# A change to a kernel

A Trainium2 kernel in raw Bass. Each change is traced through the code before it is run; then its result is given, and at the end why.

## The inputs

The reference program's inputs, by name, type and shape:

~~~text
x: float32 [4, 512, 128]
ctx_1024: float32 [4, 77, 128]
mask_1x1xSxS2_bk1: bool [1, 1, 512, 77]
g_xattn: float32 [2]
g_ffn: float32 [2]
L0_xattn_W_b: float32 [1, 128, 128]
L0_ffn_clip_x: float32 [1]
L0_ffn_clip_down: float32 [1]
L0_ffn_w_gate: float32 [352, 128]
L0_ffn_w_up: float32 [352, 128]
L0_ffn_w_down: float32 [128, 352]
L1_xattn_W_q: float32 [128, 128]
L1_xattn_W_k: float32 [128, 128]
L1_xattn_W_v: float32 [128, 128]
L1_xattn_W_o: float32 [128, 128]
L1_ffn_wqkv: float32 [24, 128]
L1_ffn_w1: float32 [8, 704, 128]
L1_ffn_w2: float32 [8, 128, 352]
~~~

## The kernel

This version passes the check below. Parts that the changes do not touch are left out, as marked.

~~~python
from contextlib import ExitStack
import numpy as np
import concourse.bass as bass
from concourse import mybir
F32, BF16, I8, I32, U32, U8 = (mybir.dt.float32, mybir.dt.bfloat16, mybir.dt.int8, mybir.dt.int32,
                               mybir.dt.uint32, mybir.dt.uint8)
ALU = mybir.AluOpType
ACT = mybir.ActivationFunctionType
AX = mybir.AxisListType
P = 128
EPS = 1e-5
QMAX = 127.0
# ... lines 13 to 15 left out
RSQRT_SEED = float(0x5F3759DF)
def flamingo_kernel(nc, x, ctx_rows, ctxT, mask, scal, wbT, w_gate, w_up, w_down,
                    wqT, wkT, wvT, woT, wqkvT, w1T, w2T, out):
    NB, S, D = x.shape
    KS = ctx_rows.shape[1]
    TB = S // P
    NT = NB * TB
    F = w_gate.shape[0]
    FC = [(c * P, min(P, F - c * P)) for c in range((F + P - 1) // P)]
    NF = len(FC)
    E = w1T.shape[0]
    H, DH = 16, 8
    HG = 32 // DH
    GC = HG * KS
    NG = H // HG
    HK = H * KS
    THIRD = (GC + 2) // 3
    HCH = [(g * GC + t * THIRD, min(THIRD, GC - t * THIRD)) for t in range(3) for g in range(NG)]
    HEADS = [(c0 // KS, (c0 + n - 1) // KS) for c0, n in HCH]
    NCH = len(HCH)
    HU = H // 2 * KS
    TOK = NB * S
    TILES_E = TOK // P
    NULL = E * TILES_E
# ... lines 40 to 45 stand in the diff
    KROWS = KM + KS
    HS = S // 2
    TR = NCH // NG
    NOWHERE = 2 * TOK
    tbl = nc.dram_tensor("expert_rows", ((NULL + 1) * P, ROW), F32, kind="Internal").ap()
    planes = nc.dram_tensor("expert_out", (2 * TOK, D), F32, kind="Internal").ap()
    ctx = ExitStack()
    with ctx:
        def sb(name, shape, dt=F32):
            return ctx.enter_context(nc.sbuf_tensor(name, shape, dt))
        def sem(name):
            return ctx.enter_context(nc.semaphore(name))
        duo = ctx.enter_context(nc.psum_tensor("duo", [P, 2, 512], F32))
# ... lines 59 to 67 stand in the diff
        ident = sb("ident", [P, P]); identb = sb("identb", [P, P], BF16)
        before = sb("before", [P, P], BF16); onesb = sb("onesb", [P, P], BF16); onesf = sb("onesf", [P, P])
        headof = sb("headof", [P, H]); tiny = sb("tiny", [P, 1]); headsel = sb("headsel", [P, HG])
        iota8 = sb("iota8", [P, TB, E])
        region = sb("region", [P, TB, E])
        tokid = sb("tokid", [P, 2, NT], I32)
# ... lines 74 to 80 stand in the diff
        winv = sb("winv", [P, 2 * NF + 1]); wq8 = sb("wq8", [P, 2 * NF, D], I8); wqb = sb("wqb", [P, 2 * NF, D], BF16)
        wguT = sb("wguT", [P, 2 * NF, P], BF16)
        wd = sb("wd", [P, F]); wd8 = sb("wd8", [P, F], I8); wdb = sb("wdb", [P, F], BF16)
        wdT = sb("wdT", [P, NF, P], BF16)
        wdrow = sb("wdrow", [P, P]); wdmul = sb("wdmul", [P, P])
        amx = sb("amx", [P, NB]); am1 = sb("am1", [P, 2]); amr = sb("amr", [1, 2])
        qs = sb("qs", [P, 2]); qi = sb("qi", [P, 2]); gus = sb("gus", [P, 2 * NF]); sdn = sb("sdn", [P, 1])
        h2T = sb("h2T", [P, NB, S]); h8 = sb("h8", [P, NB, S], I8); hb = sb("hb", [P, NB, S], BF16)
        sil = sb("sil", [P, 2, S]); amh = sb("amh", [P, NB, NF])
        NH = NB * NF * S
        space = sb("space", [P, max(NH + NH // 2 + NH // 4, 2 * NCH * S)])
        def part(at, words, pattern, dt=F32, **dims):
            v = space[:, at:at + words]
            return (v if dt == F32 else v.bitcast(dt)).rearrange(f"p ({pattern}) -> p {pattern}", **dims)
        hid = part(0, NH, "b c s", b=NB, c=NF)
        hidb = part(NH, NH // 2, "b c s", BF16, b=NB, c=NF)
        hid8 = part(NH + NH // 2, NH // 4, "b c s", I8, b=NB, c=NF)
# ... lines 98 to 111 stand in the diff
        LAP = NF * P - F
        F0 = [0, P, F - P]
        w1r = sb("w1r", [P, RING, 2 * F])
        w2_s = sb("w2_s", [P, E * NF * D])
        pay = sb("pay", [P, 2, 2, TB, ROW])
        mix = sb("mix", [P, TB, 3 * E]); qk = sb("qk", [P, TB, E, E]); qkm = sb("qkm", [P, TB, E])
        qks = sb("qks", [P, TB, E]); qkr = sb("qkr", [P, TB, E]); qkn = sb("qkn", [P, TB, E]); lg = sb("lg", [P, TB, E])
        top = sb("top", [P, TB, 8]); topi = sb("topi", [P, TB, 8], U32); topf = sb("topf", [P, TB, 2])
        oh = sb("oh", [P, 2, TB, E]); ohs = sb("ohs", [P, TB, E], BF16); prior = sb("prior", [P, NT + 1, E])
# ... lines 121 to 128 left out
        rowi = sb("rowi", [1, NTILE], I32); expi = sb("expi", [1, NTILE], I32)
        w2at = sb("w2at", [1, NTILE], I32)
# ... lines 131 to 133 left out
            used[0] += n
            names = "abcd"[:len(shape)]
            return part(used[0] - n, n, " ".join(names), **dict(zip(names, shape)))
        mpay, my, mhT = reuse(RING, ROW), reuse(RING, D), reuse(2, P)
# ... lines 138 to 153 stand in the diff
            sem(n) for n in ("am_ready", "amT_psum", "amr_ready", "amb_psum", "qscale_ready"))
        h8_ready, hb_ready, gu_psum, sil_ready, hid_ready = (
            sem(n) for n in ("h8_ready", "hb_ready", "gu_psum", "sil_ready", "hid_ready"))
        hid8_ready, hidb_ready, dn_psum, dn_ready = sem("hid8_ready"), sem("hidb_ready"), sem("dn_psum"), sem("dn_ready")
        q_psum, q_ready = sem("q_psum"), sem("q_ready")
        sC_psum, max_ready, split_ready, comb_psum, combT_ready, mneg_copied, pick_made = (
            sem(n) for n in ("sC_psum", "max_ready", "split_ready", "comb_psum", "combT_ready", "mneg_copied", "pick_made"))
        sT_psum, pT_ready, pv_psum, e_gate = sem("sT_psum"), sem("pT_ready"), sem("pv_psum"), sem("e_gate")
        ln_ready, rE_ready, oT_ready, wo_psum, xC_ready = (
            sem(n) for n in ("ln_ready", "rE_ready", "oT_ready", "wo_psum", "xC_ready"))
        mix_psum, qkm_ready, qke_ready, gd_ready, ge_ready, ohs_ready, rank_psum, slot_ready = (
            sem(n) for n in ("mix_psum", "qkm_ready", "qke_ready", "gd_ready", "ge_ready", "ohs_ready", "rank_psum", "slot_ready"))
        pay2_ready, mix_read, rank_read = sem("pay2_ready"), sem("mix_read"), sem("rank_read")
        blank_ready, tbl_blank, rows_sent = sem("blank_ready"), sem("tbl_blank"), [sem("rows_sent0"), sem("rows_sent1")]
        cnt_psum, turns_ready = sem("cnt_psum"), sem("turns_ready")
        e_load = [sem(f"e_load{i}") for i in range(RING)]
        e_scat = [sem(f"e_scat{i}") for i in range(RING)]
        e_hT_psum, e_hT, e_w1, e_sil, e_hid, e_w2, e_y = (
            sem(n) for n in ("e_hT_psum", "e_hT", "e_w1", "e_sil", "e_hid", "e_w2", "e_y"))
        lap_zero = sem("lap_zero")
        w1_load = [sem(f"w1_load{i}") for i in range(RING)]
        y_load = [sem("y_load0"), sem("y_load1")]
        out_ready, out_sent = sem("out_ready"), sem("out_sent")
# ... lines 177 to 186 left out
        quad_no = {q: n for n, q in enumerate(quads)}
        pairs = [wide[:, 0:2, :], wide[:, 2:4, :], duo[:]]
        def pair(kind, b, k, i):
            return pairs[(2 * quad_no[kind, b, k] + i) % 3]
        def emptied(place):
            kind, b, k = quads[place // 2]
            if kind == "max":
                return max_ready, 2 * (TB * b + k) + place % 2 + 1
# ... lines 195 to 200 stand in the diff
            return xs[:, b * TB:(b + 1) * TB, :]
# ... lines 202 to 213 stand in the diff
            sp.dma_start(wd[:], w_down).then_inc(ld_wb, 16)
            for t, w in ((wqT_s, wqT), (wkT_s, wkT), (wvT_s, wvT), (woT_s, woT), (wqkv_s, wqkvT)):
                sp.dma_start(t[:], w).then_inc(ld_wc, 16)
            sp.dma_start(msk[:], mask.rearrange("(j p) k -> p j k", p=P)).then_inc(ld_wc, 16)
            sp.wait_ge(va_ready, 1)
            sp.wait_ge(vblk_zero, 1)
            for c, (c0, n) in enumerate(HCH):
                for hd in range(HEADS[c][0], HEADS[c][1] + 1):
                    a, z = max(c0, hd * KS), min(c0 + n, (hd + 1) * KS)
                    l = hd % HG
                    sp.dma_start(vblk[a - c0:z - c0, c, :, l * DH:(l + 1) * DH],
                                 va[a - hd * KS:z - hd * KS, :, hd * DH:(hd + 1) * DH]).then_inc(vblk_ready, 16)
            w2v = w2_s[:].rearrange("p (e c d) -> p e c d", e=E, c=NF)
            for c, (f0, n) in enumerate(FC):
                sp.dma_start(w2v[P - n:P, :, c, :], w2T[:, f0:f0 + n, :].rearrange("e f d -> f e d")).then_inc(ld_exp, 16)
            def numbers(of, i, n, most):
                _, vs = nc.values_load_multi_w_load_instructions(
# ... lines 231 to 233 left out
            def load_w1(e, j):
                sp.dma_start(w1r[:, j, :], w1T[bass.ds(e, 1), :, :].rearrange("e d f -> d (e f)")).then_inc(w1_load[j], 16)
            def load_x(r, j):
                sp.dma_start(mpay[:, j, :], tbl[bass.ds(r, P), :]).then_inc(e_load[j], 16)
            sp.wait_ge(turns_ready, 1)
# ... lines 239 to 241 left out
            for k in range(2):
                sp.wait_ge(rows_sent[k], 16 * NT)
# ... lines 244 to 248 left out
            def next_loads(i, j, k, e, r):
                sp.wait_ge(e_w1, i - RING + 1)
                load_w1(e, j)
                sp.wait_ge(e_scat[j], 16 * k)
# ... lines 253 to 261 left out
            for j in range(RING):
                sp.wait_ge(e_scat[j], 16 * len(range(j, NTILE, RING)))
            for b in range(NB):
                if b >= 2:
                    sp.wait_ge(out_ready, b - 1)
                for k in range(2):
                    sp.dma_start(yb[:, b % 2, :, k, :], pl_v[k, b]).then_inc(y_load[b % 2], 16)
            for b in range(NB):
                sp.wait_ge(out_ready, b + 1)
                sp.dma_start(out_v[b], xb(b)).then_inc(out_sent, 16)
            sp.wait_ge(out_sent, 16 * NB)
        @block.gpsimd
        def _(pool):
            n_chain = [0]
            def link(ins):
                n_chain[0] += 1
                ins.then_inc(pool_chain, 1)
                pool.wait_ge(pool_chain, n_chain[0])
            link(pool.memset(ident[:], 0.0))
            link(pool.affine_select(out=ident[:], in_=ident[:], compare_op=ALU.not_equal, fill=1.0, base=0,
                                    pattern=[[-1, P]], channel_multiplier=1))
            pool.tensor_copy(identb[:], ident[:]).then_inc(ident_made, 1)
            pool.wait_ge(ident_made, 1)
            pool.memset(wgu[FC[-1][1]:, NF - 1::NF, :], 1.0).then_inc(pads_made, 1)
# ... lines 286 to 288 left out
            link(pool.affine_select(out=before[:], in_=onesf[:], compare_op=ALU.is_gt, fill=0.0, base=0,
                                    pattern=[[1, P]], channel_multiplier=-1))
            for t, p_, c_, n_ in ((headof, 1, -DH, H),):
                link(pool.memset(t[:], 1.0))
                link(pool.affine_select(out=t[:], in_=t[:], compare_op=ALU.is_ge, fill=0.0, base=0,
                                        pattern=[[c_, n_]], channel_multiplier=p_))
                link(pool.affine_select(out=t[:], in_=t[:], compare_op=ALU.is_ge, fill=0.0, base=DH - 1,
                                        pattern=[[-c_, n_]], channel_multiplier=-p_))
# ... lines 297 to 302 stand in the diff
                n = ((NULL + 1) // 3 + 2) // 3
# ... lines 304 to 348 stand in the diff
                pool.wait_ge(pay2_ready, b + 1)
                for j in range(TB):
                    for k in range(2):
                        t = b * TB + j
# ... lines 353 to 357 left out
            def scatter(i, j):
                pool.wait_ge(e_y, i + 1)
                pool.indirect_dma_start(planes, bass.IndirectOffsetOnAxis(ap=mpay[:, j, D:D + 1].bitcast(I32), axis=0),
# ... lines 361 to 363 left out
                scatter(i, i % RING)
        @block.scalar
        def _(act):
# ... lines 367 to 397 stand in the diff
                act.activation(hb[:, b, :], h8[:, b, :], ACT.Copy).then_inc(hb_ready, 1)
            for u in range(NB * NF):
                c, n = u % NF, FC[u % NF][1]
# ... lines 401 to 403 left out
                act.activation(sil[0:n, u % 2, :], wide[0:n, 2 * (u % 2), :], ACT.Silu, scale=gus[0:n, c:c + 1]).then_inc(sil_ready, 1)
            for b in range(NB):
                act.wait_ge(hid8_ready, b + 1)
                for c, (_, n) in enumerate(FC):
                    act.activation(hidb[0:n, b, c, :], hid8[0:n, b, c, :], ACT.Copy).then_inc(hidb_ready, 1)
            def copy_q(b):
                act.wait_ge(q_psum, b + 1)
                act.activation(qT[:, b, :], bank[1][:], ACT.Copy).then_inc(q_ready, 1)
# ... lines 412 to 414 left out
            def copy_comb(b):
                act.wait_ge(comb_psum, b + 1)
                act.activation(combT[0:KROWS, b % 2, :], bank[0][:].bitcast(BF16)[0:KROWS, 0:S], ACT.Copy).then_inc(combT_ready, 1)
            def expT(b, t, pair_no):
                if pair_no == 0:
                    act.wait_ge(sT_psum, TR * b + t + 1)
# ... lines 421 to 424 left out
                for i in range(2):
                    c = NG * t + 2 * pair_no + i
                    w = HCH[c][1]
                    act.activation(pT[0:w, (NCH * b + c) % (2 * NCH), :], pair("exp", b, t, pair_no)[0:w, i, :], ACT.Exp,
                                   scale=float(DH) ** -0.5).then_inc(pT_ready, 1)
            def recip(b, half):
# ... lines 431 to 434 left out
                act.activation(lnS[:, n % 2, :], obank(b, half)[:, HS:S], ACT.Ln, bias=tiny[:]).then_inc(ln_ready, 1)
                act.wait_ge(ln_ready, n + 1)
                act.activation(rE[:, n % 2, :], lnS[:, n % 2, :], ACT.Exp, scale=-1.0).then_inc(rE_ready, 1)
# ... lines 438 to 480 left out
            def e_copy_hT(i, p, buf=True):
# ... lines 482 to 484 left out
                act.activation(mhT[:, p, :], bank[3 * p][:, 0:P], ACT.Copy).then_inc(e_hT, 1)
# ... lines 486 to 506 left out
        def _(pe):
            def transpose_h(n, src):
                pe.wait_ge(h_ready, n + 1)
                if n >= 1:
                    pe.wait_ge(hT_ready, n)
                for j in range(TB):
# ... lines 513 to 539 stand in the diff
                    ins = pe.matmul(bank[3][:, j * P:(j + 1) * P], pTA[:, b % 2, j * P:(j + 1) * P], ctxr[:, b, :])
                ins.then_inc(oA_psum, 1)
            def weights_B():
                pe.wait_ge(wq_ready, 1)
                for c in range(2 * NF):
                    pe.transpose(wide[:, 1, :].bitcast(BF16)[:, c * P:(c + 1) * P], wqb[:, c, :], identb[:])
# ... lines 546 to 576 stand in the diff
                pe.transpose(bank[1][0:1, 320:320 + P], am1[:, k:k + 1], ident[:]).then_inc(amT_psum, 1)
                pe.wait_ge(amr_ready, k + 1)
                pe.matmul(bank[1][:, 448:449], onesf[0:1, :], amr[0:1, k:k + 1]).then_inc(amb_psum, 1)
            column_max(0)
            for u in range(NB * NF):
                b, c = divmod(u, NF)
                n = FC[c][1]
                if c == 0:
                    pe.wait_ge(hb_ready, b + 1)
                if u == 0:
                    pe.wait_ge(va_ready, 1)
                    pe.wait_ge(kT_ready, 1)
                if u >= 2:
                    pe.wait_ge(hid_ready, u - 1)
                pe.matmul(wide[0:n, 2 * (u % 2), :], wguT[:, c, 0:n], hb[:, b, :])
                pe.matmul(wide[0:n, 2 * (u % 2) + 1, :], wguT[:, NF + c, 0:n], hb[:, b, :]).then_inc(gu_psum, 1)
# ... lines 593 to 609 left out
            def query(b):
# ... lines 611 to 613 left out
                pe.matmul(bank[1][:], wqT_s[:], hT[:, b % 2, :]).then_inc(q_psum, 1)
# ... lines 615 to 766 left out
            def places(i, n):
                _, vs = nc.values_load_multi_w_load_instructions(
# ... lines 769 to 790 left out
            pe.wait_ge(ld_exp, 16 * NF)
            pe.wait_ge(lap_zero, 1)
# ... lines 793 to 815 left out
        def _(dve):
            n_chain = [0]
            def link(ins):
# ... lines 819 to 839 stand in the diff
                for k in range(3):
                    link(dve.tensor_tensor(t, y, y, ALU.mult))
# ... lines 842 to 849 stand in the diff
                    ins = dve.tensor_scalar(dst[:, j, :], xs[:, (n % NB) * TB + j, :],
                                            mv[:, n, j, 0:1], rstd[:, n, j:j + 1], ALU.subtract, ALU.mult)
                ins.then_inc(h_ready, 1)
# ... lines 853 to 867 stand in the diff
                link(dve.tensor_scalar(rA[:, b, :], rA[:, b, :], th[:, 0:1], None, ALU.mult))
            def A3(b):
                dve.wait_ge(oA_psum, b + 1)
                for j in range(TB):
                    t = b * TB + j
                    ins = dve.scalar_tensor_tensor(out=xs[:, t, :], in0=bank[3][:, j * P:(j + 1) * P], scalar=rA[:, b, j:j + 1],
                                                   in1=xs[:, t, :], op0=ALU.mult, op1=ALU.add)
                ins.then_inc(xA_ready, 1)
                dve.wait_ge(xA_ready, b + 1)
                stats(NB + b)
            def A4(b):
                normalise(NB + b, h[:, b % 2])
                link(dve.tensor_reduce(amx[:, b:b + 1], h[:, b % 2], AX.XY, ALU.max, apply_absolute_value=True))
            def weights_B():
                dve.wait_ge(ld_wb, 80)
                dve.wait_ge(pads_made, 1)
                dve.tensor_reduce(wam[:, 0:2 * NF], wgu[:], AX.X, ALU.max, apply_absolute_value=True)
# ... lines 885 to 937 stand in the diff
                dve.wait_ge(amT_psum, k + 1)
                dve.tensor_reduce(amr[0:1, k:k + 1], bank[1][0:1, 320:320 + P], AX.X, ALU.max).then_inc(amr_ready, 1)
                dve.wait_ge(amb_psum, k + 1)
                link(dve.tensor_scalar(qs[:, k:k + 1], bank[1][:, 448:449], sg[:, k:k + 1], 1.0 / QMAX, ALU.mult, ALU.mult))
                link(dve.reciprocal(qi[:, k:k + 1], qs[:, k:k + 1]))
            link(dve.tensor_scalar(sg[:], th[:, 4:6], 0.5, 0.5, ALU.mult, ALU.add))
# ... lines 944 to 946 left out
            for b in range(NB):
                dve.wait_ge(hT_ready, NB + b + 1)
                dve.tensor_scalar(h8[:, b, :], h2T[:, b, :], qi[:, 0:1], None, ALU.mult).then_inc(h8_ready, 1)
# ... lines 950 to 966 left out
            def max_of(b, j):
                dve.wait_ge(sC_psum, TB * b + j + 1)
                for i in range(2):
                    dve.tensor_reduce(mC[:, b % 2, j, i * 2 * HG:(i + 1) * 2 * HG].rearrange("p (g l) -> p g l", g=2),
                                      pair("max", b, j, i)[:, :, 0:GC].rearrange("p g (l k) -> p g l k", l=HG),
                                      AX.X, ALU.max).then_inc(max_ready, 1)
            for b in range(NB + 1):
                if b < NB:
                    dve.wait_ge(dn_psum, b + 1)
                    dve.tensor_tensor(dn[:, b % 2], bank[2 + b % 2][:].rearrange("p (j d) -> p j d", j=TB),
                                      wdmul[:, None, :].broadcast_to([P, TB, D]), ALU.mult).then_inc(dn_ready, 1)
# ... lines 978 to 1177 left out
~~~

## The check

Each version is built for the chip and then run in the instruction-level simulator with its race detector on. The run must end, and the outputs must be finite and agree with the reference within bounds. A version can fail by a data race, a semaphore race, a deadlock, NaN or inf, wrong values, a read of memory that it has not written, or a refusal by the build. The simulator fills memory that was never written with NaN and refuses most reads of bytes that still belong to an earlier tile.

## Change 1, to the kernel above

~~~diff
--- before.py
+++ after.py
@@ -40,6 +40,7 @@
     NTILE = (2 * TOK + E * (P - 1)) // P
     ROW = D + 4
     RING = 8
+    WARM = 6
     LOOPS = (NTILE - 4) // RING
     NPART = 3
     KM = NPART * H
@@ -59,9 +60,9 @@
         bank = [ctx.enter_context(nc.psum_tensor(f"bank{i}", [P, 512], F32)) for i in range(2)] + [duo[:, 0, :], duo[:, 1, :]]
         wide = ctx.enter_context(nc.psum_tensor("wide", [P, 4, 512], F32))
         xs = sb("xs", [P, NT, D])
-        st = sb("st", [P, 2, TB, 6])
+        st = sb("st", [P, NB, TB, 6])
         mv = sb("mv", [P, 4 * NB, TB, 2])
-        rv = sb("rv", [P, NB, TB]); rt = sb("rt", [P, NB, TB]); rvp = sb("rvp", [P, TB]); rtp = sb("rtp", [P, TB])
+        rv = sb("rv", [P, NB, TB]); rt = sb("rt", [P, NB, TB]); rvp = sb("rvp", [P, NB - 1, TB]); rtp = sb("rtp", [P, NB - 1, TB])
         rstd = sb("rstd", [P, 4 * NB, TB])
         h = sb("h", [P, 2, TB, D])
         hT = sb("hT", [P, 2, S])
@@ -74,7 +75,7 @@
         scl = sb("scl", [P, 6]); th = sb("th", [P, 6]); sg = sb("sg", [P, 2])
         wbT_s = sb("wbT_s", [P, P]); ctxT_s = sb("ctxT_s", [P, NB * KS]); ctxr = sb("ctxr", [KS, NB, D])
         mA = sb("mA", [P, NB * KS])
-        nmA = sb("nmA", [P, NB, TB]); pA = sb("pA", [P, 2, TB, KS])
+        nmA = sb("nmA", [P, NB, TB]); pA = sb("pA", [P, NB, TB, KS])
         sumA = sb("sumA", [P, NB, TB]); rA = sb("rA", [P, NB, TB])
         pTA = sb("pTA", [KS, 2, S])
         wgu = sb("wgu", [P, 2 * NF, D]); wam = sb("wam", [P, 2 * NF + 1]); wsc = sb("wsc", [P, 2 * NF + 1])
@@ -98,14 +99,14 @@
         pT = part(0, 2 * NCH * S, "c s", c=2 * NCH)
         dn = sb("dn", [P, 2, TB, D])
         wqT_s = sb("wqT_s", [P, P]); wkT_s = sb("wkT_s", [P, P]); wvT_s = sb("wvT_s", [P, P]); woT_s = sb("woT_s", [P, P])
-        kT = sb("kT", [P, NB * KS]); kblk = sb("kblk", [P, NB, GC])
+        kblk = sb("kblk", [P, NB, GC])
         va = sb("va", [KS, NB, D]); vblk = sb("vblk", [P, NCH, NB, HG * DH])
         msk = sb("msk", [P, TB, KS], U8); mneg = sb("mneg", [P, TB, KS], BF16)
         qT = h2T
         mC = sb("mC", [P, 2, TB, H]); mR = sb("mR", [P, TB, H])
         comb = sb("comb", [P, 2, TB, KROWS], BF16)
         combT = sb("combT", [P, 2, S], BF16)
-        pick = sb("pick", [P, H, KS], BF16)
+        pick = sb("pick", [P, H, KS], BF16); partof = sb("partof", [P, H])
         hones = sb("hones", [P, TR, HG * DH])
         lnS = sb("lnS", [P, 2, HS]); rE = sb("rE", [P, 2, HS]); rN = sb("rN", [P, 2, HS]); oT = sb("oT", [P, S])
         wqkv_s = sb("wqkv_s", [P, 3 * E])
@@ -138,16 +139,16 @@
         msil, mhidT = reuse(2, NF, P), reuse(2, NF, P)
         yb = reuse(2, TB, 2, D)
         ld_x = [sem(f"ld_x{b}") for b in range(NB)]
-        ld_ctx, ld_scal, ld_wb, ld_wc, ld_exp = sem("ld_ctx"), sem("ld_scal"), sem("ld_wb"), sem("ld_wc"), sem("ld_exp")
+        ld_ctx, ld_ctxr, ld_scal, ld_wb, ld_wc, ld_exp = sem("ld_ctx"), sem("ld_ctxr"), sem("ld_scal"), sem("ld_wb"), sem("ld_wc"), sem("ld_exp")
         ident_made, pads_made, consts_made = sem("ident_made"), sem("pads_made"), sem("consts_made")
         pool_chain, dve_chain, act_chain = sem("pool_chain"), sem("dve_chain"), sem("act_chain")
         stats_ready, rstd_ready, h_ready, hT_psum, hT_ready = (sem("stats_ready"), sem("rstd_ready"), sem("h_ready"),
                                                                sem("hT_psum"), sem("hT_ready"))
         gates_ready = sem("gates_ready")
         mA_psum, mA_ready = sem("mA_psum"), sem("mA_ready")
-        sA_psum, sA_sub, pA_ready, pTA_psum, pTA_ready, oA_psum, xA_ready = (
-            sem(n) for n in ("sA_psum", "sA_sub", "pA_ready", "pTA_psum", "pTA_ready", "oA_psum", "xA_ready"))
-        wq_ready, wT_psum, wT_ready, wdrow_psum = sem("wq_ready"), sem("wT_psum"), sem("wT_ready"), sem("wdrow_psum")
+        sA_psum, nmA_ready, pA_ready, pTA_psum, pTA_ready, oA_psum, xA_ready = (
+            sem(n) for n in ("sA_psum", "nmA_ready", "pA_ready", "pTA_psum", "pTA_ready", "oA_psum", "xA_ready"))
+        wq8_ready, wq_ready, wT_psum, wT_ready, wdrow_psum, hsel_ready = sem("wq8_ready"), sem("wq_ready"), sem("wT_psum"), sem("wT_ready"), sem("wdrow_psum"), sem("hsel_ready")
         kv_psum, kT_ready, va_ready, vblk_zero, vblk_ready, mneg_ready = (
             sem(n) for n in ("kv_psum", "kT_ready", "va_ready", "vblk_zero", "vblk_ready", "mneg_ready"))
         am_ready, amT_psum, amr_ready, amb_psum, qscale_ready = (
@@ -195,6 +196,9 @@
             return pT_ready, NG * (TR * b + k) + 2 * (place % 2 + 1)
         def obank(b, half):
             return bank[2] if b == NB - 1 and half else bank[1][:]
+        def sbank(b):
+            return wide[:, 3, :] if b % 2 else bank[1][:]
+        rsqrt_turns = [1] + [NB + b for b in range(NB - 1)] + list(range(2 * NB, 3 * NB + 2))
         def keys(t):
             return slice(THIRD * t, THIRD * t + HCH[NG * t][1])
         def xb(b):
@@ -202,12 +206,8 @@
         block = ctx.enter_context(nc.Block())
         @block.sync
         def _(sp):
-            sp.dma_start(wbT_s[:], wbT).then_inc(ld_ctx, 16)
-            sp.dma_start(ctxT_s[:], ctxT).then_inc(ld_ctx, 16)
             for b in range(NB):
                 sp.dma_start(xb(b), x_v[b]).then_inc(ld_x[b], 16)
-            sp.dma_start(scl[:], scal[None, :].broadcast_to([P, 6])).then_inc(ld_scal, 16)
-            sp.dma_start(ctxr[:], ctx_rows.rearrange("b k d -> k b d")).then_inc(ld_ctx, 16)
             for w, k in ((w_gate, 0), (w_up, NF)):
                 sp.dma_start(wgu[:, k:k + 2, :], w[0:2 * P, :].rearrange("(c p) d -> p c d", p=P)).then_inc(ld_wb, 16)
                 sp.dma_start(wgu[0:FC[-1][1], k + 2, :], w[2 * P:F, :]).then_inc(ld_wb, 16)
@@ -297,6 +297,38 @@
             link(pool.memset(tiny[:], TINY))
             pool.memset(onesb[:], 1.0).then_inc(consts_made, 1)
             pool.wait_ge(consts_made, 2)
+            pool.iota(iota8[:], [[0, TB], [1, E]], base=0, channel_multiplier=0, allow_small_or_imprecise_dtypes=True)
+            pool.iota(region[:], [[0, TB], [TILES_E * P, E]], base=0, channel_multiplier=0,
+                      allow_small_or_imprecise_dtypes=True)
+            pool.iota(tokid[:], [[TOK, 2], [P, NT]], base=0, channel_multiplier=1)
+            link(pool.memset(hones[:], 1.0))
+            hv = hones[:].rearrange("p t (l d) -> p t l d", l=HG)
+            link(pool.affine_select(out=hv, in_=hv, compare_op=ALU.is_ge, fill=0.0, base=0,
+                                    pattern=[[THIRD, TR], [-KS, HG], [0, DH]], channel_multiplier=1))
+            link(pool.affine_select(out=hv, in_=hv, compare_op=ALU.is_ge, fill=0.0, base=KS - 1,
+                                    pattern=[[-THIRD, TR], [KS, HG], [0, DH]], channel_multiplier=-1))
+            def rsqrt(n):
+                turn_ = rsqrt_turns.index(n) + 1
+                pool.wait_ge(stats_ready, turn_)
+                k = NB - 1 if n == 1 else 1
+                y, v, t = rstd[:, n:n + k, :], rvp[:, 0:k, :], rtp[:, 0:k, :]
+                link(pool.tensor_scalar(v, mv[:, n:n + k, :, 1], EPS, None, ALU.add))
+                link(pool.tensor_scalar(y.bitcast(I32), v.bitcast(I32), -0.5, RSQRT_SEED, ALU.mult, ALU.add))
+                for k in range(3):
+                    link(pool.tensor_tensor(t, y, y, ALU.mult))
+                    link(pool.tensor_tensor(t, t, v, ALU.mult))
+                    link(pool.tensor_scalar(t, t, -0.5, 1.5, ALU.mult, ALU.add))
+                    ins = pool.tensor_tensor(y, y, t, ALU.mult)
+                    if k < 2:
+                        link(ins)
+                ins.then_inc(rstd_ready, 1)
+                pool.wait_ge(rstd_ready, turn_)
+            for n in rsqrt_turns[0:NB]:
+                rsqrt(n)
+            link(pool.tensor_tensor(partof[:], ident[:, 0:H], ident[:, H:2 * H], ALU.add))
+            link(pool.tensor_tensor(partof[:], partof[:], ident[:, 2 * H:KM], ALU.add))
+            pool.tensor_tensor(pick[:], partof[:, :, None].broadcast_to([P, H, KS]),
+                               ident[:, None, KM:KROWS].broadcast_to([P, H, KS]), ALU.add).then_inc(pick_made, 1)
             link(pool.memset(blank[:], 0.0))
             link(pool.memset(blank[:, :, D:D + 1].bitcast(I32), NOWHERE))
             for k in range(3):
@@ -304,45 +336,13 @@
                 a, z = k * n, min((k + 1) * n, (NULL + 1) // 3)
                 pool.dma_start(tbl_v[:, a:z, :], blank[:].rearrange("p r c -> p (r c)")[:, None, :]
                                .broadcast_to([P, z - a, 3 * ROW])).then_inc(tbl_blank, 16)
-            pool.memset(vblk[:], 0.0).then_inc(vblk_zero, 1)
-            pool.memset(w2_s[0:LAP, :].rearrange("p (e c d) -> p e c d", e=E, c=NF)[:, :, NF - 1, :], 0.0).then_inc(lap_zero, 1)
-            pool.iota(iota8[:], [[0, TB], [1, E]], base=0, channel_multiplier=0, allow_small_or_imprecise_dtypes=True)
-            pool.iota(region[:], [[0, TB], [TILES_E * P, E]], base=0, channel_multiplier=0,
-                      allow_small_or_imprecise_dtypes=True)
-            pool.iota(tokid[:], [[TOK, 2], [P, NT]], base=0, channel_multiplier=1)
             pool.iota(turn[:], [[1, NTILE], [0, E]], base=0, channel_multiplier=0, allow_small_or_imprecise_dtypes=True)
             pool.memset(pay[:], 0.0)
             pool.memset(prior[:, 0, :], 0.0).then_inc(consts_made, 1)
-            def rsqrt(n):
-                pool.wait_ge(stats_ready, n - 2 * NB + 1)
-                y = rstd[:, n, :]
-                link(pool.tensor_scalar(rvp[:], mv[:, n, :, 1], EPS, None, ALU.add))
-                link(pool.tensor_scalar(y.bitcast(I32), rvp[:].bitcast(I32), -0.5, RSQRT_SEED, ALU.mult, ALU.add))
-                for k in range(3):
-                    link(pool.tensor_tensor(rtp[:], y, y, ALU.mult))
-                    link(pool.tensor_tensor(rtp[:], rtp[:], rvp[:], ALU.mult))
-                    link(pool.tensor_scalar(rtp[:], rtp[:], -0.5, 1.5, ALU.mult, ALU.add))
-                    ins = pool.tensor_tensor(y, y, rtp[:], ALU.mult)
-                    if k < 2:
-                        link(ins)
-                ins.then_inc(rstd_ready, 1)
-                pool.wait_ge(rstd_ready, n - 2 * NB + 1)
-            link(pool.memset(hones[:], 1.0))
-            hv = hones[:].rearrange("p t (l d) -> p t l d", l=HG)
-            link(pool.affine_select(out=hv, in_=hv, compare_op=ALU.is_ge, fill=0.0, base=0,
-                                    pattern=[[THIRD, TR], [-KS, HG], [0, DH]], channel_multiplier=1))
-            link(pool.affine_select(out=hv, in_=hv, compare_op=ALU.is_ge, fill=0.0, base=KS - 1,
-                                    pattern=[[-THIRD, TR], [KS, HG], [0, DH]], channel_multiplier=-1))
-            link(pool.memset(pick[:], 0.0))
-            for k in range(NPART):
-                link(pool.affine_select(out=pick[:], in_=pick[:], compare_op=ALU.not_equal, fill=1.0, base=k * H,
-                                        pattern=[[1, H], [0, KS]], channel_multiplier=-1))
-            pool.affine_select(out=pick[:], in_=pick[:], compare_op=ALU.not_equal, fill=1.0, base=KM,
-                               pattern=[[0, H], [1, KS]], channel_multiplier=-1).then_inc(pick_made, 1)
             pool.wait_ge(mneg_ready, 1)
             for k in range(2):
                 pool.tensor_copy(comb[:, k, :, KM:KROWS], mneg[:]).then_inc(mneg_copied, 1)
-            for n in range(2 * NB, 3 * NB + 2):
+            for n in rsqrt_turns[NB:]:
                 rsqrt(n)
             def send(b):
                 pool.wait_ge(slot_ready, b + 1)
@@ -367,31 +367,70 @@
             def copy_hT(n, dst):
                 act.wait_ge(hT_psum, n + 1)
                 act.activation(dst, bank[0][:], ACT.Copy).then_inc(hT_ready, 1)
+            act.dma_start(wbT_s[:], wbT).then_inc(ld_ctx, 16)
+            act.dma_start(ctxT_s[:], ctxT).then_inc(ld_ctx, 16)
+            act.dma_start(scl[:], scal[None, :].broadcast_to([P, 6])).then_inc(ld_scal, 16)
+            act.dma_start(ctxr[:], ctx_rows.rearrange("b k d -> k b d")).then_inc(ld_ctxr, 16)
+            act.wait_ge(ident_made, 1)
+            act.activation(vblk[:].rearrange("p c b d -> p c (b d)"), ident[:, None, :].broadcast_to([P, NCH, P]), ACT.Copy,
+                           scale=0.0).then_inc(vblk_zero, 1)
+            act.activation(w2_s[0:LAP, :].rearrange("p (e c d) -> p e c d", e=E, c=NF)[:, :, NF - 1, :],
+                           ident[0:LAP, None, :].broadcast_to([LAP, E, P]), ACT.Copy, scale=0.0).then_inc(lap_zero, 1)
             act.wait_ge(ld_scal, 16)
             act.activation(th[:, 0:4], scl[:, 0:4], ACT.Tanh).then_inc(act_chain, 1)
             act.activation(th[:, 4:6], scl[:, 4:6], ACT.Tanh, scale=0.5).then_inc(gates_ready, 1)
+            act.wait_ge(mA_psum, 1)
+            act.activation(mA[:], wide[:, 1, 0:NB * KS], ACT.Copy).then_inc(mA_ready, 1)
             def A0(b):
                 if b >= 2:
                     act.wait_ge(sA_psum, b - 1)
                 copy_hT(b, hT[:, b % 2, :])
             def A1(b):
-                act.wait_ge(sA_sub, b + 1)
-                act.activation(pA[:, b % 2], pA[:, b % 2], ACT.Exp).then_inc(pA_ready, 1)
+                act.wait_ge(nmA_ready, b + 1)
+                for j in range(TB):
+                    ins = act.activation(pA[:, b, j, :], sbank(b)[:, j * KS:(j + 1) * KS], ACT.Exp, bias=nmA[:, b, j:j + 1])
+                ins.then_inc(pA_ready, 1)
             def A2(b):
                 act.wait_ge(pTA_psum, b + 1)
                 if b >= 2:
                     act.wait_ge(oA_psum, b - 1)
                 act.activation(pTA[:, b % 2, :], bank[2][0:KS, :], ACT.Copy).then_inc(pTA_ready, 1)
-            for b in range(2):
-                A0(b)
-            for s in range(NB + 1):
-                if s < NB:
-                    A1(s)
-                if s + 2 < NB:
-                    A0(s + 2)
-                if 0 <= s - 1 < NB:
-                    A2(s - 1)
-            for b in range(NB):
+            def weights_B():
+                act.wait_ge(wq8_ready, 1)
+                act.activation(wqb[:], wq8[:], ACT.Copy)
+                act.activation(wdb[:], wd8[:], ACT.Copy).then_inc(wq_ready, 1)
+                act.wait_ge(wT_psum, 1)
+                act.wait_ge(wdrow_psum, 1)
+                act.activation(wguT[:].rearrange("p c f -> p (c f)"), wide[:, 1, :].bitcast(BF16)[:, 0:2 * NF * P], ACT.Copy)
+                for c, (_, n) in enumerate(FC):
+                    act.activation(wdT[0:n, c, :], wide[0:n, 2, :].bitcast(BF16)[:, c * P:(c + 1) * P], ACT.Copy)
+                act.activation(wdrow[:], wide[:, 2, 2 * P:3 * P], ACT.Copy).then_inc(wT_ready, 1)
+            def weights_C():
+                act.wait_ge(kv_psum, 1)
+                act.wait_ge(hsel_ready, 1)
+                for l in range(HG):
+                    ins = act.activation(kblk[:, :, l * KS:(l + 1) * KS], wide[:, 1, 0:NB * KS].rearrange("p (b k) -> p b k", b=NB),
+                                         ACT.Copy, scale=headsel[:, l:l + 1])
+                ins.then_inc(kT_ready, 1)
+                act.wait_ge(kv_psum, 2)
+                act.activation(va[:], wide[0:KS, 3, :].rearrange("p (b d) -> p b d", b=NB), ACT.Copy).then_inc(va_ready, 1)
+            A0(0)
+            A1(0)
+            A0(1)
+            A2(0)
+            A0(2)
+            A0(3)
+            A1(1)
+            A2(1)
+            A1(2)
+            A1(3)
+            weights_B()
+            A2(2)
+            copy_hT(NB, h2T[:, 0, :])
+            A2(3)
+            copy_hT(NB + 1, h2T[:, 1, :])
+            weights_C()
+            for b in range(2, NB):
                 copy_hT(NB + b, h2T[:, b, :])
             for b in range(NB):
                 act.wait_ge(h8_ready, b + 1)
@@ -513,27 +552,40 @@
                     ins = pe.transpose(bank[0][:, j * P:(j + 1) * P], src[:, j, :], ident[:])
                 ins.then_inc(hT_psum, 1)
             pe.wait_ge(ident_made, 1)
-            pe.wait_ge(ld_ctx, 48)
-            pe.matmul(wide[:, 0, 0:NB * KS], wbT_s[:], ctxT_s[:]).then_inc(mA_psum, 1)
+            def keep_warm(count):
+                for i in range(count):
+                    pe.matmul(wide[:, 0, 0:P], identb[:], identb[:])
+            keep_warm(24)
+            pe.wait_ge(ld_ctx, 32)
+            pe.matmul(wide[:, 1, 0:NB * KS], wbT_s[:], ctxT_s[:]).then_inc(mA_psum, 1)
+            keep_warm(24)
+            def A0(n):
+                keep_warm(WARM)
+                transpose_h(n, h[:, n % 2])
             def A1(b):
+                keep_warm(WARM)
                 pe.wait_ge(hT_ready, b + 1)
                 if b == 0:
                     pe.wait_ge(mA_ready, 1)
-                if b >= 1:
-                    pe.wait_ge(sA_sub, b)
-                for j in range(TB):
-                    ins = pe.matmul(bank[1][:, j * KS:(j + 1) * KS], hT[:, b % 2, j * P:(j + 1) * P],
+                if b >= 2:
+                    pe.wait_ge(pA_ready, b - 1)
+                for j in range(TB):
+                    ins = pe.matmul(sbank(b)[:, j * KS:(j + 1) * KS], hT[:, b % 2, j * P:(j + 1) * P],
                                     mA[:, b * KS:(b + 1) * KS])
                 ins.then_inc(sA_psum, 1)
             def A2(b):
+                keep_warm(WARM)
                 pe.wait_ge(pA_ready, b + 1)
                 if b >= 1:
                     pe.wait_ge(pTA_ready, b)
                 for j in range(TB):
-                    ins = pe.transpose(bank[2][0:KS, j * P:(j + 1) * P], pA[:, b % 2, j, :], ident[:])
+                    ins = pe.transpose(bank[2][0:KS, j * P:(j + 1) * P], pA[:, b, j, :], ident[:])
                 ins.then_inc(pTA_psum, 1)
             def A3(b):
+                keep_warm(WARM)
                 pe.wait_ge(pTA_ready, b + 1)
+                if b == 0:
+                    pe.wait_ge(ld_ctxr, 16)
                 if b >= 1:
                     pe.wait_ge(xA_ready, b)
                 for j in range(TB):
@@ -546,31 +598,37 @@
                 for c, (f0, n) in enumerate(FC):
                     ins = pe.transpose(wide[0:n, 2, :].bitcast(BF16)[:, c * P:(c + 1) * P], wdb[:, f0:f0 + n], identb[:])
                 ins.then_inc(wT_psum, 1)
-                pe.matmul(wide[:, 3, 0:P], wsc[:, 2 * NF:2 * NF + 1].broadcast_to([P, P]), ident[:]).then_inc(wdrow_psum, 1)
+                pe.matmul(wide[:, 2, 2 * P:3 * P], wsc[:, 2 * NF:2 * NF + 1].broadcast_to([P, P]), ident[:]).then_inc(wdrow_psum, 1)
             def weights_C():
                 pe.wait_ge(ld_wc, 96)
                 pe.wait_ge(wT_ready, 1)
-                pe.matmul(wide[:, 0, 0:NB * KS], wkT_s[:], ctxT_s[:]).then_inc(kv_psum, 1)
+                pe.wait_ge(pA_ready, NB)
+                pe.matmul(wide[:, 1, 0:NB * KS], wkT_s[:], ctxT_s[:]).then_inc(kv_psum, 1)
                 for b in range(NB):
-                    ins = pe.matmul(wide[0:KS, 1, b * P:(b + 1) * P], ctxT_s[:, b * KS:(b + 1) * KS], wvT_s[:])
+                    ins = pe.matmul(wide[0:KS, 3, b * P:(b + 1) * P], ctxT_s[:, b * KS:(b + 1) * KS], wvT_s[:])
                 ins.then_inc(kv_psum, 1)
-            for b in range(2):
-                transpose_h(b, h[:, b % 2])
-            for s in range(NB + 2):
-                if s < NB:
-                    A1(s)
-                if s + 2 < NB:
-                    transpose_h(s + 2, h[:, s % 2])
-                if 0 <= s - 2 < NB:
-                    A3(s - 2)
-                if 0 <= s - 1 < NB:
-                    A2(s - 1)
-                if s == NB - 1:
-                    weights_B()
-                if s == NB:
-                    weights_C()
-            for b in range(NB):
-                transpose_h(NB + b, h[:, b % 2])
+            A0(0)
+            A1(0)
+            A0(1)
+            A2(0)
+            A1(1)
+            A0(2)
+            A3(0)
+            A0(3)
+            A1(2)
+            A1(3)
+            A2(1)
+            A3(1)
+            weights_B()
+            A2(2)
+            A3(2)
+            A0(NB)
+            A2(3)
+            A3(3)
+            A0(NB + 1)
+            weights_C()
+            A0(NB + 2)
+            A0(NB + 3)
             def column_max(k):
                 pe.wait_ge(am_ready, k + 1)
                 pe.wait_ge(consts_made, 1)
@@ -819,21 +877,54 @@
                 n_chain[0] += 1
                 ins.then_inc(dve_chain, 1)
                 dve.wait_ge(dve_chain, n_chain[0])
+            def own_rsqrt(n):
+                return n == 0 or n == 2 * NB - 1 or n >= 3 * NB + 2
+            def bn_stat(n, j):
+                return dve.bn_stats(st[:, n % NB, j, :], xs[:, (n % NB) * TB + j, :])
+            def bn_sum(n, j):
+                return dve.bn_aggr(mv[:, n, j, :], st[:, n % NB, j, :])
             def stats(n):
                 for j in range(TB):
-                    ins = dve.bn_stats(st[:, n % 2, j, :], xs[:, (n % NB) * TB + j, :])
+                    ins = bn_stat(n, j)
                 link(ins)
                 for j in range(TB):
-                    ins = dve.bn_aggr(mv[:, n, j, :], st[:, n % 2, j, :])
-                if 2 * NB <= n < 3 * NB + 2:
-                    ins.then_inc(stats_ready, 1)
-                elif n >= 3 * NB:
+                    ins = bn_sum(n, j)
+                if own_rsqrt(n):
                     link(ins)
                     rsqrt(mv[:, n, :, 1], rstd[:, n, :], rv[:, 0], rt[:, 0])
-                elif n % NB == NB - 1:
-                    link(ins)
-                    n -= NB - 1
-                    rsqrt(mv[:, n:n + NB, :, 1], rstd[:, n:n + NB, :], rv[:], rt[:])
+                else:
+                    ins.then_inc(stats_ready, 1)
+            def first_stats():
+                dve.wait_ge(ld_x[0], 16)
+                for j in range(TB):
+                    ins = bn_stat(0, j)
+                link(ins)
+                for j in range(TB):
+                    ins = bn_sum(0, j)
+                link(ins)
+                at = [TB]
+                def link_over(ins):
+                    n_chain[0] += 1
+                    ins.then_inc(dve_chain, 1)
+                    n, j = divmod(at[0], TB)
+                    at[0] += 1
+                    if n < NB:
+                        if j == 0:
+                            dve.wait_ge(ld_x[n], 16)
+                        bn_stat(n, j)
+                    dve.wait_ge(dve_chain, n_chain[0])
+                y, v, t = rstd[:, 0, :], rv[:, 0], rt[:, 0]
+                link_over(dve.tensor_scalar(v, mv[:, 0, :, 1], EPS, None, ALU.add))
+                link_over(dve.tensor_scalar(y.bitcast(I32), v.bitcast(I32), -0.5, RSQRT_SEED, ALU.mult, ALU.add))
+                for k in range(3):
+                    link_over(dve.tensor_tensor(t, y, y, ALU.mult))
+                    link_over(dve.scalar_tensor_tensor(out=t, in0=t, scalar=-0.5, in1=v, op0=ALU.mult, op1=ALU.mult))
+                    link_over(dve.scalar_tensor_tensor(out=y, in0=t, scalar=1.5, in1=y, op0=ALU.add, op1=ALU.mult))
+                link(bn_stat(NB - 1, TB - 1))
+                for n in range(1, NB):
+                    for j in range(TB):
+                        ins = bn_sum(n, j)
+                ins.then_inc(stats_ready, 1)
             def rsqrt(var, y, v, t):
                 link(dve.tensor_scalar(v, var, EPS, None, ALU.add))
                 link(dve.tensor_scalar(y.bitcast(I32), v.bitcast(I32), -0.5, RSQRT_SEED, ALU.mult, ALU.add))
@@ -842,8 +933,8 @@
                     link(dve.scalar_tensor_tensor(out=t, in0=t, scalar=-0.5, in1=v, op0=ALU.mult, op1=ALU.mult))
                     link(dve.scalar_tensor_tensor(out=y, in0=t, scalar=1.5, in1=y, op0=ALU.add, op1=ALU.mult))
             def normalise(n, dst):
-                if 2 * NB <= n < 3 * NB + 2:
-                    dve.wait_ge(rstd_ready, n - 2 * NB + 1)
+                if not own_rsqrt(n):
+                    dve.wait_ge(rstd_ready, rsqrt_turns.index(1 if n < NB else n) + 1)
                 if n >= 2:
                     dve.wait_ge(hT_psum, n - 1)
                 for j in range(TB):
@@ -853,15 +944,11 @@
                 dve.wait_ge(h_ready, n + 1)
             def A1(b):
                 dve.wait_ge(sA_psum, b + 1)
-                s = bank[1][:, 0:TB * KS].rearrange("p (j k) -> p j k", k=KS)
-                link(dve.tensor_reduce(nmA[:, b, :], s, AX.X, ALU.max))
-                if b >= 2:
-                    dve.wait_ge(pTA_psum, b - 1)
-                dve.tensor_tensor(pA[:, b % 2], s, nmA[:, b, :, None].broadcast_to([P, TB, KS]),
-                                  ALU.subtract).then_inc(sA_sub, 1)
+                dve.tensor_reduce(nmA[:, b, :], sbank(b)[:, 0:TB * KS].rearrange("p (j k) -> p j k", k=KS), AX.X, ALU.max,
+                                  negate=True).then_inc(nmA_ready, 1)
             def A2(b):
                 dve.wait_ge(pA_ready, b + 1)
-                link(dve.tensor_reduce(sumA[:, b, :], pA[:, b % 2], AX.X, ALU.add))
+                link(dve.tensor_reduce(sumA[:, b, :], pA[:, b], AX.X, ALU.add))
                 link(dve.reciprocal(rA[:, b, :], sumA[:, b, :]))
                 if b == 0:
                     dve.wait_ge(gates_ready, 1)
@@ -885,53 +972,38 @@
                 link(dve.tensor_reduce(wam[:, 2 * NF:], wd[:], AX.X, ALU.max, apply_absolute_value=True))
                 link(dve.tensor_scalar(wsc[:], wam[:], 1.0 / QMAX, None, ALU.mult))
                 link(dve.reciprocal(winv[:], wsc[:]))
+            def weights_B2():
                 dve.tensor_tensor(wq8[:], wgu[:], winv[:, 0:2 * NF, None].broadcast_to([P, 2 * NF, D]), ALU.mult)
-                link(dve.tensor_scalar(wd8[:], wd[:], winv[:, 2 * NF:], None, ALU.mult))
-                dve.tensor_copy(wqb[:], wq8[:])
-                dve.tensor_copy(wdb[:], wd8[:]).then_inc(wq_ready, 1)
-            def weights_B2():
-                dve.wait_ge(wT_psum, 1)
-                dve.tensor_copy(wguT[:].rearrange("p c f -> p (c f)"), wide[:, 1, :].bitcast(BF16)[:, 0:2 * NF * P])
-                for c, (_, n) in enumerate(FC):
-                    dve.tensor_copy(wdT[0:n, c, :], wide[0:n, 2, :].bitcast(BF16)[:, c * P:(c + 1) * P])
-                dve.wait_ge(wdrow_psum, 1)
-                dve.tensor_copy(wdrow[:], wide[:, 3, 0:P]).then_inc(wT_ready, 1)
+                dve.tensor_scalar(wd8[:], wd[:], winv[:, 2 * NF:], None, ALU.mult).then_inc(wq8_ready, 1)
             def weights_C():
-                dve.wait_ge(kv_psum, 1)
                 dve.wait_ge(consts_made, 2)
-                dve.tensor_reduce(headsel[:], headof[:].rearrange("p (g l) -> p l g", g=NG), AX.X, ALU.add)
-                link(dve.tensor_copy(kT[:], wide[:, 0, 0:NB * KS]))
-                for l in range(HG):
-                    ins = dve.tensor_scalar(kblk[:, :, l * KS:(l + 1) * KS], kT[:].rearrange("p (b k) -> p b k", b=NB),
-                                            headsel[:, l:l + 1], None, ALU.mult)
-                ins.then_inc(kT_ready, 1)
-                dve.wait_ge(kv_psum, 2)
-                dve.tensor_copy(va[:], wide[0:KS, 1, :].rearrange("p (b d) -> p b d", b=NB)).then_inc(va_ready, 1)
+                dve.tensor_reduce(headsel[:], headof[:].rearrange("p (g l) -> p l g", g=NG), AX.X, ALU.add).then_inc(hsel_ready, 1)
+                dve.wait_ge(ld_wc, 96)
                 dve.tensor_scalar(mneg[:], msk[:], -BIG, None, ALU.mult).then_inc(mneg_ready, 1)
-            for b in range(NB):
-                dve.wait_ge(ld_x[b], 16)
-                stats(b)
-            dve.wait_ge(mA_psum, 1)
-            dve.tensor_copy(mA[:], wide[:, 0, 0:NB * KS]).then_inc(mA_ready, 1)
-            for b in range(2):
-                normalise(b, h[:, b % 2])
-            for s in range(NB + 2):
-                if s < NB:
-                    A1(s)
-                if s + 2 < NB:
-                    normalise(s + 2, h[:, s % 2])
-                if 0 <= s - 2 < NB:
-                    A3(s - 2)
-                if 0 <= s - 1 < NB:
-                    A2(s - 1)
-                if s == NB - 2:
-                    weights_B()
-                if s == NB - 1:
-                    weights_B2()
-                if s == NB:
-                    weights_C()
-            for b in range(NB):
-                A4(b)
+            first_stats()
+            normalise(0, h[:, 0])
+            weights_B()
+            A1(0)
+            normalise(1, h[:, 1])
+            normalise(2, h[:, 0])
+            A2(0)
+            normalise(3, h[:, 1])
+            A1(1)
+            A3(0)
+            A1(2)
+            A1(3)
+            weights_B2()
+            A2(1)
+            A3(1)
+            A2(2)
+            A4(0)
+            A3(2)
+            A2(3)
+            A4(1)
+            A3(3)
+            weights_C()
+            A4(2)
+            A4(3)
             def quant_scale(k, src):
                 link(dve.tensor_reduce(am1[:, k:k + 1], src, AX.XY if k else AX.X, ALU.max))
                 dve.sem_inc(am_ready, 1)
~~~

### Trace

1. The diff in order.
 - `WARM`; `st`, `rvp`, `rtp`, `pA` grow; `kT` goes; `partof` is new.
 - Semaphores: `ld_ctxr`, `nmA_ready`, `wq8_ready`, `hsel_ready` are new; `sA_sub` goes.
 - `sbank(b)` is bank[1] or wide bank 3; `rsqrt_turns` is new.
 - Four loads move from SP to the ACT queue.
 - Pool: iotas and `hones` move up, `rsqrt` serves turns 1, 4, 5, 6 too, `pick` is built by adds, and the `vblk` and `w2_s` zeroing leaves.
 - ACT gains that zeroing, the `mA` copy, exp with bias, weight copies, `kblk` and `va`.
 - PE gains `keep_warm` into wide bank 0; `mA` moves to bank 1, `wdrow` to bank 2, `va` to bank 3, and the order is unrolled.
 - DVE gains `first_stats`, `own_rsqrt` and a new order.

2. Sizes. `wide[0:KS, 3, :]` split as `b d` with D=128 gives NB=4. The h transposes fill one 512-column bank, so S=512 and TB=4. FC has three chunks (NF=3). SBUF growth is mainly two more `pA` slots less `kT`, a few KiB at most; the total cannot be formed.

3. `first_stats`: do eleven `link_over` calls cover the remaining bn_stats? There are 2 + 3*3 = 11 calls and `at` runs 4..14, that is (1,0) to (3,2). `link(bn_stat(NB - 1, TB - 1))` adds (3,3), making 12 of 12. The x wait falls at j=0 of each n. Each `link_over` waits on the chain value of its own arithmetic instruction before the next one reads it, so the Vector read-after-write hazard named in the Trainium skill's VectorE page is covered by a semaphore. The bn_sums come after the last linked bn_stat.

4. Turns. `rsqrt_turns` = [1,4,5,6,8,...,13]. `stats_ready` increments: `first_stats` gives 1, stats(4..6) give 2..4, stats(8) gives 5. Pool waits for 1,2,3,4 and then 5..10. Turn 1 takes k=NB-1=3 rows, rstd[1..3], using `rvp[:, 0:3]`. The later `for k in range(3)` rebinds k only after the slices exist. `normalise(1..3)` waits 1, `normalise(4)` waits 2, `normalise(6)` waits 4; 0, 7 and n>=14 are computed on DVE and linked. The counts agree.

5. Deadlock: the unrolled orders, run by hand.
 - norm0, PE A0(0), ACT A0(0), PE A1(0) (sA=1), DVE A1(0) (nmA=1), ACT A1(0) (pA=1).
 - DVE norm1 (rstd 1) and norm2 (hT_psum>=1). PE A0(1), ACT A0(1), PE A2(0), ACT A2(0), PE A1(1) (sA=2), A0(2), A3(0) (oA=1).
 - DVE norm3 needs hT_psum 2, present. PE A0(3) needs hT_ready 3: ACT A0(2) needs sA 1, present. ACT A0(3) needs sA 2, present.
 - DVE A1(1) then ACT A1(1) (pA=2); DVE A3(0) (xA=1). PE A1(2) needs pA 1, A1(3) needs pA 2, A2(1) needs pTA_ready 1, A3(1) needs pTA_ready 2 and xA 1; all arrive.
 - DVE A1(2), A1(3), weights_B2 release ACT A1(2), A1(3), weights_B; `wq_ready` releases PE weights_B, and ACT then finds wT_psum and wdrow_psum.
 - PE A2(2) (pA 3), ACT A2(2) (oA 1), PE A3(2) (xA 2 from DVE A3(1)). DVE A4(0) needs rstd 2 and hT_psum 3. PE A0(4), ACT copy 4, PE A2(3), ACT A2(3), then PE A3(3) with xA 3 from DVE A3(2). DVE A4(1) gives h_ready 6 for A0(5).
 - PE weights_C needs ld_wc 96, wT_ready and pA 4. ACT weights_C needs `hsel_ready` from DVE weights_C. Then A0(6) and A0(7) follow A4(2) and A4(3), whose hT_psum 5 and 6 exist.
 No cycle. SP's `va_ready` and `vblk_zero` waits come after all six `ld_wc` loads are issued.

6. PSUM. Can PE overwrite a score bank still being read? A1(b) for b>=2 waits `pA_ready, b - 1`, so ACT has read the scores of b-2, and ACT itself waited `nmA_ready` after DVE's read of that same bank. Two readers never share the bank in time, as the Trainium skill's PSUM page demands. Bank wide 3 is rewritten for `va` only after `pA_ready, NB`.

7. Wide 1 holds `mA` (ACT copy; PE waits `mA_ready`), then the weight transposes, then k behind `wT_ready`. In wide 2, three bf16 transposes fill words 0..191 and `wdrow` words 256..383, disjoint; ACT waits for both semaphores before reading. Clearing written-bits is harmless since nothing accumulates there. Wide 0 receives only warm matmuls until gate/up; those are all PE, in program order. The u=0 matmul waits `va_ready` and `kT_ready`, which cover later use of banks 1 to 3.

8. `hT`: ACT A0(2) rewrites slot 0 after sA_psum 1, when PE A1(0) has finished. `h`: norm n waits hT_psum n-1. `pTA` slot 0 at b=2 waits oA_psum 1. `pA` has a slot per b, so the removed `pTA_psum` wait leaves nothing unguarded.

9. Values. Exp(s + nmA) with `negate=True` on the maximum equals the former exp(s - max). `pick`: partof is 1 where p is h, 16+h or 32+h, and the ident columns from KM=48 add the k rows; the two never overlap, so the entries match the former selects. `kblk` applies `headsel` as per-partition scale, an operand form ACTIVATE has. Zeroing is 0.0 times finite ident, after `ident_made`.

10. Moved writers: who guards `wdrow`, once written by DVE and now by ACT? Its reader is in unprinted lines. DVE waits hT_ready NB+1 before h8, and ACT issues that copy after weights_B in its strict FIFO queue, so the printed lines order any reader after that point. `vblk` is awaited by SP through `vblk_zero`, and `lap_zero` by PE; `w2_s[0:LAP]` is disjoint from the load at partitions P-n onward. `ctxr` has its own semaphore, awaited at A3(0). `mneg` now waits `ld_wc, 96` itself. `keep_warm` reads `identb` after `ident_made`.

11. Pool: `hones` and the moved iotas precede `pick_made` and the last `consts_made`; the partof adds are linked. The early rsqrt waits depend on DVE work that needs no later Pool output.

12. Forecast: no fault found. The riskiest new access is the score bank shared by DVE, ACT and PE, closed by `nmA_ready` and `pe.wait_ge(pA_ready, b - 1)`. The residual risk is a hidden reader of `wdrow` or a builder limit. A pass is expected.

Verdict before the run: it passes the check (chance of passing: 86 in 100).

### Result

The version passed the check. It also gave the right result on a Trainium2 chip.

## Why change 1 passed

A near version failed with a data race:

~~~text
PsumBankConflict: PSUM bank conflict (core 0): Activation READ(wide) and the earlier PE WRITE(wide) both use PSUM bank 4, partitions 0-31, and nothing orders them: the earlier instruction is PE instruction #45 and engine Activation is only synchronized with PE instructions through #25.
Prior Instruction I-1508 :  PE Matmult out=[dt.float32@wide_set+320:[[2048, 128], [1, 128]]] in=[dt.bfloat16@identb_set:[[128, 128], [1, 128]], dt.bfloat16@identb_set:[[128, 128], [1, 128]]] start_tensor_calc=True stop_tensor_calc=True tile_size=(128, 128) tile_position=(0, 0) 
[cut]
~~~

From that version to this one (the hunks that bear on the fault; 6 others are left out):

~~~diff
--- before.py
+++ after.py
@@ -381,5 +381,5 @@
             act.activation(th[:, 4:6], scl[:, 4:6], ACT.Tanh, scale=0.5).then_inc(gates_ready, 1)
             act.wait_ge(mA_psum, 1)
-            act.activation(mA[:], wide[:, 0, 0:NB * KS], ACT.Copy).then_inc(mA_ready, 1)
+            act.activation(mA[:], wide[:, 1, 0:NB * KS], ACT.Copy).then_inc(mA_ready, 1)
             def A0(b):
                 if b >= 2:
@@ -412,5 +410,5 @@
                 act.wait_ge(hsel_ready, 1)
                 for l in range(HG):
-                    ins = act.activation(kblk[:, :, l * KS:(l + 1) * KS], wide[:, 0, 0:NB * KS].rearrange("p (b k) -> p b k", b=NB),
+                    ins = act.activation(kblk[:, :, l * KS:(l + 1) * KS], wide[:, 1, 0:NB * KS].rearrange("p (b k) -> p b k", b=NB),
                                          ACT.Copy, scale=headsel[:, l:l + 1])
                 ins.then_inc(kT_ready, 1)
@@ -557,8 +555,8 @@
             def keep_warm(count):
                 for i in range(count):
-                    pe.matmul(wide[:, 0, 320:320 + P], identb[:], identb[:])
+                    pe.matmul(wide[:, 0, 0:P], identb[:], identb[:])
             keep_warm(24)
             pe.wait_ge(ld_ctx, 32)
-            pe.matmul(wide[:, 0, 0:NB * KS], wbT_s[:], ctxT_s[:]).then_inc(mA_psum, 1)
+            pe.matmul(wide[:, 1, 0:NB * KS], wbT_s[:], ctxT_s[:]).then_inc(mA_psum, 1)
             keep_warm(24)
             def A0(n):
@@ -604,6 +602,7 @@
             def weights_C():
                 pe.wait_ge(ld_wc, 96)
+                pe.wait_ge(wT_ready, 1)
                 pe.wait_ge(pA_ready, NB)
-                pe.matmul(wide[:, 0, 0:NB * KS], wkT_s[:], ctxT_s[:]).then_inc(kv_psum, 1)
+                pe.matmul(wide[:, 1, 0:NB * KS], wkT_s[:], ctxT_s[:]).then_inc(kv_psum, 1)
                 for b in range(NB):
                     ins = pe.matmul(wide[0:KS, 3, b * P:(b + 1) * P], ctxT_s[:, b * KS:(b + 1) * KS], wvT_s[:])
~~~

The easiest place to break is `keep_warm`: its matmuls carry no semaphore, so only the semaphore of a later PE instruction can order another engine after them. They are safe only if no other engine touches their bank while they may run. Here they write `wide[:, 0, 0:P]`, while `mA` and the k product go to `wide[:, 1, 0:NB * KS]`, and ACT reads them there. The next printed use of wide bank 0 is the gate/up matmul, on PE itself.

In the near version `keep_warm` wrote `wide[:, 0, 320:320 + P]`, and `mA` stood in columns 0 to NB*KS of that same bank. The columns are disjoint, the bank is not. The message shows a write at `wide_set+320` of `identb` by `identb`, so the PE side is a warm matmul. `duo`, `bank0` and `bank1` take banks 0 to 3, which makes bank 4 wide bank 0. The ACT read is likely the `mA` copy: 24 warm matmuls plus the `mA` matmul make 25, the synchronised point, and #45 falls in the second `keep_warm(24)`.

The rule comes from the message and from the Trainium skill's PSUM page: order engines by bank and quadrant, not by address. The near `kblk` read from bank 0 likely had the same exposure to the warm matmuls of A0(NB + 2); no run shows that one.

The trace in hindsight. Step 7 decided it: "Wide 0 receives only warm matmuls until gate/up". It also closes the reuse of wide banks 1 and 2. The counts hold on recounting: 11 `link_over` calls plus one make 12 bn_stats, ten rsqrt turns, `ld_wb` 80 and `ld_wc` 96. Step 12 names the score banks as the riskiest access; the near run points to the unsignalled warm matmuls instead, which step 7 had closed. Step 10 rests on an unprinted reader of `wdrow`, and step 2 left the space total unformed; the pass settles both for this build.

To carry over. When filler matmuls without a semaphore are added on PE, check that no other engine reads or writes their PSUM bank in the same quadrants while they may run. Disjoint columns of the bank are not enough.
